# A change to a kernel

A Trainium2 kernel in raw Bass. Each change is traced through the code before it is run; then its result is given, and at the end why.

## The inputs

From the reference program:

~~~python
kernel_name = 'mk_gnn_preln_d4_gnn_r32_31e075'
~~~

The reference program's inputs, by name, type and shape:

~~~text
x: float32 [3125, 128]
src: int32 [50000]
dst: int32 [50000]
L0_gnn_W_lin: float32 [128, 128]
L0_gnn_W_agg: float32 [128, 128]
L1_gnn_W_l1: float32 [256, 128]
L1_gnn_b_l1: float32 [256]
L1_gnn_W_r1: float32 [256, 128]
L1_gnn_W_l2: float32 [256, 256]
L1_gnn_b_l2: float32 [256]
L1_gnn_W_r2: float32 [256, 256]
L1_gnn_res1_W: float32 [256, 128]
L1_gnn_res1_b: float32 [256]
L1_gnn_res2_W: float32 [256, 128]
L1_gnn_res2_b: float32 [256]
L1_gnn_fc1_W: float32 [256, 256]
L1_gnn_fc1_b: float32 [256]
L1_gnn_fc2_W: float32 [256, 256]
L1_gnn_fc2_b: float32 [256]
L1_gnn_fc3_W: float32 [128, 256]
L1_gnn_fc3_b: float32 [128]
L2_gnn_W_self: float32 [128, 128]
L2_gnn_b_self: float32 [128]
L2_gnn_W_nei: float32 [128, 128]
L2_gnn_b_nei: float32 [128]
L3_gnn_W: float32 [128, 128]
L3_gnn_W_self: float32 [128, 128]
L3_gnn_a_in: float32 [4, 64]
L3_gnn_a_out: float32 [4, 64]
L3_gnn_bias: float32 [128]
L3_gnn_ln_gamma: float32 [128]
L3_gnn_ln_beta: float32 [128]
~~~

## The kernel

This version passes the check below. Parts that the changes do not touch are left out, as marked.

~~~python
from contextlib import ExitStack
import numpy as np
import concourse.bass as bass
from concourse import mybir
F32 = mybir.dt.float32
F16 = mybir.dt.float16
BF16 = mybir.dt.bfloat16
I32 = mybir.dt.int32
ALU = mybir.AluOpType
ACT = mybir.ActivationFunctionType
AX_X = mybir.AxisListType.X
P = 128
N_NODES, N_EDGES, D = 3125, 50000, 128
TILES = -(-N_NODES // P)
NP_ = TILES * P
# ... lines 16 to 18 left out
GROUP = 8
SLOTS = 2 * GROUP
LAP = 4
BANDS = 2
BW = NP_ // BANDS
BQ = 4
CELLS = TILES * BANDS
BUCKETS = (TILES, CELLS)
# ... lines 27 to 29 left out
CH = tuple(chunk_bound(b) for b in BUCKETS)
CHUNKS = max(CH)
ST = tuple(c // SLOTS for c in CH)
GR = tuple(c // GROUP for c in CH)
LP = tuple(c // (GROUP * LAP) for c in CH)
SB = (0, ST[0])
GB = (0, GR[0])
CB = (0, CH[0])
LB = (0, LP[0])
# ... lines 39 to 43 left out
HEADS, HD = 4, 32
H1 = 256
SC = 4 * HEADS
SPLIT = 3
ROW_ATT = D + SPLIT * HEADS
RING1 = 3
NEG_BIG = -float(2.0 ** 100)
BANK = 512
DEG_COL = NP_
LAST = BUCKETS[0] - 1
C_ID, C_TRI, C_TRII, C_IOTA, C_ONE, C_PID = 0, 128, 256, 384, 384 + CHUNKS, 384 + CHUNKS + 128
C_PICK = C_PID + 1
C_ALL = C_PICK + HEADS * P
BASE = 8
SIGNS = SPLIT * HEADS + 2 * BASE + BASE // 2
_W = [("L0_lin", D), ("L0_agg", D), ("l1", H1), ("r1", H1), ("l2", 2 * H1), ("r2", 2 * H1), ("res1", H1),
      ("res2", H1), ("fc1", 2 * H1), ("fc2", 2 * H1), ("fc3", 2 * D), ("L2_self", D), ("L2_nei", D),
      ("L3_W", D), ("L3_self", D), ("L3_WT", D)]
W_AT = {}
# ... lines 63 to 78 left out
def gnn_kernel(nc, edges, x_in, consts, steps, weights, bias_cols, bias_rows, attn, out):
    with ExitStack() as ctx:
# ... lines 81 to 86 left out
        PS = ctx.enter_context(nc.psum_tensor("PS", [P, 8 * BANK], F32))
# ... lines 88 to 99 left out
        brow = sb("brow", [P, ROWS, D])
        rowsum = sb("rowsum", [P, D])
        attn_sb = sb("attn_sb", [P, SC])
        Wx = sb("Wx", [P, SC])
        x = sb("x", [P, TILES, D])
        h = sb("h", [P, TILES, D])
        rdeg = sb("rdeg", [P, NP_])
        st = sb("st", [P, 8, TILES])
        parts = sb("parts", [P, 2, TILES, SPLIT * HEADS])
# ... lines 109 to 111 left out
        idx = sb("idx", [P, 2, CHUNKS], I32)
        key = sb("key", [P, 2, CHUNKS])
        tile_off = sb("tile_off", [1, 2, CHUNKS], I32)
        chunk_tile = sb("chunk_tile", [P, 2, CHUNKS], F16)
        tile_sel = sb("tile_sel", [TILES, 2, CHUNKS])
        cnt = sb("cnt", [P, 6, CELLS])
        cnt_i = sb("cnt_i", [P, 2, CELLS], I32)
        col = sb("col", [CELLS, 4])
        col_i = sb("col_i", [CELLS, 2], I32)
        score_buf = sb("score_buf", [P, 2, GROUP, SIGNS], BF16)
        exs = sb("exs", [P, 2, GROUP, SPLIT * HEADS], BF16)
# ... lines 123 to 125 left out
        def view(at, width, rows=P):
            return arena[0:rows, at:at + width]
# ... lines 128 to 135 left out
        def three(a):
            return [a[:, s * NP_ // 2:(s + 1) * NP_ // 2].bitcast(BF16).rearrange("p (t f) -> p t f", t=TILES)
                    for s in range(SPLIT)]
        h_flat = h[:, :, :].rearrange("p t f -> p (t f)")
        narrow = three(view(16000, SPLIT * NP_ // 2))
        wide = (three(view(19200, SPLIT * NP_ // 2)),
# ... lines 142 to 145 left out
        halves = [view(24000 + s * BW // 2, BW // 2).bitcast(F16) for s in range(HALVES)]
        place_at = ((0, 5000, 10000, 20800, 22000, 22200, 22648), (0, 10000, 20000, 21600, 22800, 24800, 25248))
        steps_h = view(26400, BW // 2).bitcast(F16)
        tabs = view(27200, CHUNKS + CELLS, 1).bitcast(I32)
        cell_turn, cell_end = tabs[:, 0:CHUNKS], tabs[:, CHUNKS:CHUNKS + CELLS]
# ... lines 151 to 153 left out
        back_i = view(28512, CH[0]).bitcast(I32)
# ... lines 155 to 158 left out
        dst_in = view(6656, CH[1])
        RING_D, RING_S, RING_A = 4, 2, 4
        oh_d = [view(7200 + s * BW // 2, BW // 2).bitcast(F16) for s in range(RING_D)]
        oh_s = [view(10400 + s * GROUP * P // 2, GROUP * P // 2).bitcast(F16).rearrange("p (c j) -> p c j", j=GROUP)
                for s in range(RING_S)]
        stage = [view(11424 + s * BW // 2, BW // 2).bitcast(F16) for s in range(RING_A)]
# ... lines 165 to 167 left out
        EDGE = [HEADS * c for c in CH]
        RING2 = LAP
        big = view(0, 9 * EDGE[1])
        OH = view(21056, SLOTS * P).rearrange("p (s e) -> p s e", s=SLOTS)
# ... lines 172 to 175 left out
        ring2 = big[:, 0:RING2 * GROUP * ROW_ATT].rearrange("p (b j f) -> p b j f", b=RING2, j=GROUP)
        G_flat = view(18816, SLOTS * ROW_ATT)
        OH_flat = view(21056, SLOTS * P)
        def heads(at, d):
            return big[:, at * EDGE[d]:(at + 1) * EDGE[d]].rearrange("p (h k) -> p h k", h=HEADS)
        def pairs(at, d):
            return big[:, at * EDGE[d]:(at + 2) * EDGE[d]].rearrange("p (q k) -> p q k", q=2 * HEADS)
        mrb = [big[:, 0:3 * e].bitcast(BF16).rearrange("p (s q k) -> p s q k", s=SPLIT, q=2 * HEADS) for e in EDGE]
# ... lines 184 to 187 left out
        exb = [big[:, 6 * e:6 * e + SPLIT * e // 2].bitcast(BF16).rearrange("p (s h k) -> p s h k", s=SPLIT, h=HEADS)
# ... lines 189 to 193 left out
        sE = [a[:, 0:SPLIT * e // 2].bitcast(BF16).rearrange("p (k c) -> p k c", c=SPLIT * HEADS)
              for a, e in ((h[:, :, :].rearrange("p t f -> p (t f)"), EDGE[0]), (W, EDGE[1]))]
        low = [W[:, at:at + c].bitcast(BF16).rearrange("p (k n) -> p k n", n=2) for at, c in ((2688, CH[0]), (3104, CH[1]))]
        high = [W[:, at:at + c // 2].bitcast(BF16) for at, c in ((3552, CH[0]), (3760, CH[1]))]
# ... lines 198 to 201 left out
        ex_at = PS[:, 7 * BANK + P:7 * BANK + P + RING2 * GROUP * HEADS].rearrange("p (k h) -> p k h", h=HEADS)
        OHw = G_flat[:, 0:GROUP * P].bitcast(BF16).rearrange("p (g j e) -> p g j e", g=2, j=GROUP)
        ohT = G_flat[:, 0:LAP * GROUP * P // 2].bitcast(BF16).rearrange("p (g j e) -> p g j e", g=LAP, j=GROUP)
        A = dram("A", [NP_, NP_], F16)
        order0 = dram("order0", [P * CH[0], 1], I32)
        T_att = [dram(f"T_att{d}", [NP_, ROW_ATT]) for d in range(2)]
        spill = dram("spill", [P, sum(CH) * ROW_ATT])
# ... lines 209 to 220 left out
        pads_written, scattered, order0_here = sem("pads_written"), sem("scattered"), sem("order0_here")
        order0_ready = sem("order0_ready")
        apart_ready, apart_seen = sem("apart_ready"), sem("apart_seen")
        src_ready, dst_ready, chunk_done = sem("src_ready"), sem("dst_ready"), sem("chunk_done")
        cell_out, slot_free = sem("cell_out"), sem("slot_free")
# ... lines 226 to 233 left out
        table = {n: sem(f"table_{n}") for n in ("att0", "att1")}
# ... lines 235 to 247 left out
        proj_summed, proj_ready = sem("proj_summed"), sem("proj_ready")
        score_summed, parts_ready = sem("score_summed"), sem("parts_ready")
# ... lines 250 to 254 left out
        scores_here, scores_brought = sem("scores_here"), sem("scores_brought")
        landed1 = [[sem(f"landed1_{b}_{q}") for q in range(2)] for b in range(RING1)]
# ... lines 257 to 261 left out
        back = [sem(f"back{i}") for i in range(RING2)]
        oh_third, oh_cast, scaled_ready = sem("oh_third"), sem("oh_cast"), sem("scaled_ready")
        weighed, weighted_done, den_ready = sem("weighed"), sem("weighted_done"), sem("den_ready")
        x_final, stored = sem("x_final"), sem("stored")
        dve_link = linker(nc.vector, dve_step)
# ... lines 267 to 270 left out
        COUNT, EARLIER, TOTAL, UPTO = SORT, SORT + CELLS, SORT + 2 * CELLS, SORT + 2 * CELLS + 1
        PROD = 4
        def place_views(d):
            m, s, pr, ev, cl, cm, ed = place_at[d]
            c = BUCKETS[d]
            return (view(m, c * EC // 2, EP).bitcast(F16), view(s, c * EC // 2, EP).bitcast(F16),
                    view(pr, PROD * EC, EP).rearrange("p (a b) -> p a b", a=PROD),
                    view(ev, 3 * EC, EP).bitcast(I32).rearrange("p (a b) -> p a b", a=3),
                    view(cl, EC // 2, EP).bitcast(F16), view(cm, CH[d], c),
                    view(ed, 2 * EC, EP).bitcast(I32).rearrange("p (a b) -> p a b", a=2))
        def place_dve(v, d):
# ... lines 282 to 286 left out
            if d == 0:
                dve_link(v.tensor_scalar(ev_i[:, 0, :], dst_i, 7, None, ALU.arith_shift_right))
                dve_link(v.tensor_copy(cell_h, ev_i[:, 0, :]))
            else:
                v.tensor_scalar(ev_i[:, 0, :], src_i, 7, None, ALU.arith_shift_right)
                dve_link(v.tensor_scalar(ev_i[:, 1, :], dst_i, float(BW), None, ALU.is_ge))
                dve_link(v.scalar_tensor_tensor(cell_h, ev_i[:, 0, :], float(BANDS), ev_i[:, 1, :], ALU.mult, ALU.add))
# ... lines 294 to 305 left out
            dve_link(v.tensor_scalar(k_i, n_i, 7, None, ALU.arith_shift_right))
# ... lines 307 to 309 left out
            dve_link(v.tensor_scalar(col_i[0:c, 1:2], col_i[0:c, 0:1], 7, None, ALU.arith_shift_right))
# ... lines 311 to 313 left out
            v.tensor_scalar(past, iota[0:c, 0:CH[d]], col[0:c, 1:2], None, ALU.is_ge).then_inc(bounds_ready, 1)
# ... lines 315 to 319 left out
            cell = PS[:, SORT:SORT + CH[d]]
            if d == 0:
                v.tensor_copy(tile_off[0:1, d, 0:CH[d]], cell[0:1, :])
                dve_link(v.tensor_copy(chunk_tile[:, d, 0:CH[d]], cell))
            else:
                cell_i = idx[:, 1, :]
                dve_link(v.tensor_copy(cell_i, cell))
                dve_link(v.tensor_scalar(cell_turn, cell_i[0:1, :], BANDS - 1, None, ALU.bitwise_and))
                dve_link(v.scalar_tensor_tensor(cell_turn, cell_turn, float(BQ * BANK), cell_i[0:1, :], ALU.mult, ALU.add))
                v.tensor_scalar(cell_turn, cell_turn, 1.0, None, ALU.add)
                v.tensor_copy(cell_end, upto[0:1, :])
                v.tensor_scalar(tile_off[0:1, d, :], cell_i[0:1, :], 1, None, ALU.arith_shift_right)
                dve_link(v.tensor_scalar(key[:, 1, :].bitcast(I32), cell_i, 1, None, ALU.arith_shift_right))
                v.memset(cell_end[:, CELLS - 1:CELLS], CH[d])
                dve_link(v.tensor_copy(chunk_tile[:, d, :], key[:, 1, :].bitcast(I32)))
            v.tensor_scalar(tile_sel[:, d, 0:CH[d]], chunk_tile[0:TILES, d, 0:CH[d]], pid[0:TILES, :], None, ALU.is_equal)
# ... lines 336 to 342 left out
            if d == 0:
                dve_link(v.tensor_scalar(ev_i[:, 0, :], dst_i, P - 1, None, ALU.bitwise_and))
                dve_link(v.tensor_scalar(ev_i[:, 1, :], src_i, 256.0, 1.0, ALU.mult, ALU.add))
                dve_link(v.tensor_tensor(packed, ev_i[:, 0, :], ev_i[:, 1, :], ALU.add))
            else:
                dve_link(v.tensor_scalar(ev_i[:, 0, :], src_i, P - 1, None, ALU.bitwise_and))
                v.tensor_scalar(v1, ev_i[:, 0, :], 1.0, None, ALU.add)
                dve_link(v.scalar_tensor_tensor(v0, ev_i[:, 1, :], -float(BW), dst_i, ALU.mult, ALU.add))
# ... lines 351 to 353 left out
            v.tensor_scalar(ev_i[:, 1, :], ev_i[:, 0, :], 7, None, ALU.arith_shift_right)
            dve_link(v.tensor_scalar(ev_i[:, 2, :], ev_i[:, 0, :], P - 1, None, ALU.bitwise_and))
            if d == 0:
                v.scalar_tensor_tensor(addr, ev_i[:, 2, :], float(CH[0]), ev_i[:, 1, :], ALU.mult, ALU.add) \
# ... lines 358 to 363 left out
        def prod_before(d):
            return CELLS * (1 - d)
# ... lines 366 to 377 left out
        def place_tiles_pe(t, d):
            c = BUCKETS[d]
            t.wait_ge(bounds_ready, d_turn(d))
            t.matmul(PS[:, SORT:SORT + CH[d]], ones[0:c - 1, :], place_views(d)[5][0:c - 1, :],
# ... lines 382 to 389 left out
        def permute_dve(v):
            def group(i, g, first=False):
                if not first:
                    v.wait_ge(perm0_used, 4 * i + g - 3)
                for j in range(U0):
                    c = bass.ds((4 * i + g) * U0 + j, 1)
                    v.tensor_scalar(A0[g][:, j, :], steps_h[0:EP, 0:CH[1]], sort_v[:, 0, c], None, ALU.is_equal)
                    if j < ACT_COLS:
                        last = v.tensor_scalar(eq0[:, g, j, :], steps_h[0:EP, 0:P], sort_v[:, 1, c], None, ALU.is_equal)
                    else:
                        for k in range(2):
                            last = v.tensor_scalar(B0[:, g, j, k, :], steps_h[0:EP, 0:P], sort_v[:, 1, c],
                                                   sort_v[:, 2 + k, c], ALU.is_equal, ALU.mult)
                last.then_inc(eq_ready, 1)
            for g in range(4):
                group(0, g, True)
            with v.Fori(1, LAPS0) as i:
                for g in range(4):
                    group(i, g)
            v.wait_ge(perm0_used, 4 * LAPS0)
            v.tensor_scalar(key[:, 1, :], PS[:, 5 * BANK:5 * BANK + CH[1]], -1.0, None, ALU.add)
            v.tensor_scalar(dst_in, PS[:, 4 * BANK:4 * BANK + CH[1]], -1.0, None, ALU.add).then_inc(sorted_ready, 1)
        def permute_act(a):
            with a.Fori(0, LAPS0) as i:
                for g in range(4):
                    a.wait_ge(eq_ready, 4 * i + g + 1)
                    for j in range(ACT_COLS):
                        for k in range(2):
                            c = bass.ds((4 * i + g) * U0 + j, 1)
                            last = a.activation(B0[:, g, j, k, :], eq0[:, g, j, :], ACT.Copy, scale=sort_v[:, 2 + k, c])
                    last.then_inc(payload_ready, 1)
        def permute_pe(t):
            for k in (4, 5):
                clear_bank(t, k)
            with t.Fori(0, LAPS0) as i:
                for g in range(4):
                    t.wait_ge(payload_ready, 4 * i + g + 1)
                    for j in range(U0):
                        for k in range(2):
                            at = (4 + k) * BANK
                            last = add_to(t, PS[:, at:at + CH[1]], B0[:, g, j, k, :], A0[g][:, j, :])
                    last.then_inc(perm0_used, 1)
        def clear_bank(t, k, n=BANK):
            t.matmul(PS[:, k * BANK:k * BANK + n], zeros[:, 0:P], zeros[:, 0:n], start=True, stop=False,
                     skip_group_check=True)
        def clear_psum(t):
            for k in range(7):
# ... lines 437 to 448 stand in the diff
            def chunk(i, s, first):
                if not first:
                    v.wait_ge(chunk_done, RING_D * i + s - RING_D + 1)
                v.tensor_scalar(oh_d[s], steps_h, dst_in[:, bass.ds(RING_D * i + s, 1)], None, ALU.is_equal) \
                    .then_inc(dst_ready, 1)
            def sources(i, s, first):
                if not first:
                    v.wait_ge(chunk_done, (RING_S * i + s - RING_S + 1) * GROUP)
                c = bass.ds((RING_S * i + s) * GROUP, GROUP)
                v.tensor_tensor(oh_s[s], iota_8, key_h[:, c].unsqueeze(1).to_broadcast([P, P, GROUP]), ALU.is_equal) \
                    .then_inc(src_ready, 1)
            v.wait_ge(sorted_ready, 1)
            v.tensor_copy(iota_8, steps_h[:, 0:P].unsqueeze(2).to_broadcast([P, P, GROUP]))
            dve_link(v.tensor_copy(key_h, key[:, 1, :]))
            per = GROUP // RING_D
            for s in range(RING_S):
                sources(0, s, True)
                for q in range(per):
                    for j in range(RING_D):
                        chunk(s * per + q, j, s == 0 and q == 0)
            with v.Fori(1, GR[1] // RING_S) as i:
                for s in range(RING_S):
                    sources(i, s, False)
                    for q in range(per):
                        for j in range(RING_D):
                            chunk((i * RING_S + s) * per + q, j, False)
        def build_pe(t):
# ... lines 476 to 495 stand in the diff
            for c in range(CELLS):
                end = a.value_load(cell_end[:, c:c + 1], min_val=1, max_val=CH[1])
                a.wait_ge(chunk_done, end)
                if c >= RING_A:
                    a.wait_ge(a_written[c % RING_A], 16 * (c // RING_A))
                    a.wait_ge(cell_counted, c - RING_A + 1)
                s = slot(c % BANDS)
                out_ = stage[c % RING_A].rearrange("p (b n) -> p b n", b=BQ)
                a.copy(out_, s).then_inc(cell_out, 1)
                a.wait_ge(cell_out, c + 1)
                a.activation(s, s, ACT.Copy, scale=0.0).then_inc(slot_free, 1)
        HT_BLOCKS = -(-TILES // 4)
        def count_pool(p):
            p.wait_ge(lo_ready, 1)
            for c in range(CELLS):
                at = dst_sum[:, c % BANDS * BW:(c % BANDS + 1) * BW]
                p.wait_ge(cell_out, c + 1)
                if c < BANDS:
                    p.tensor_copy(at, stage[c % RING_A]).then_inc(cell_counted, 1)
                else:
                    p.wait_ge(cell_counted, c - BANDS + 1)
                    p.tensor_tensor(at, at, stage[c % RING_A], ALU.add).then_inc(cell_counted, 1)
# ... lines 518 to 520 left out
        def dst_degree_pe(t, m):
            if m == 0:
                t.wait_ge(cell_counted, CELLS)
# ... lines 524 to 535 left out
        def build_sp(sp):
            for c in range(CELLS):
                k, b = c // BANDS, c % BANDS
                sp.wait_ge(cell_out, c + 1)
                sp.dma_start(A[k * P:(k + 1) * P, b * BW:(b + 1) * BW], stage[c % RING_A]).then_inc(a_written[c % RING_A], 16)
            for s in range(RING_A):
                sp.wait_ge(a_written[s], 16 * len(range(s, CELLS, RING_A)))
# ... lines 543 to 554 left out
        def halves_sp(sp):
            sp.wait_ge(strip_used, 2 * TILES)
            sp.wait_ge(strip_counted, TILES)
            for n in range(BANDS * TILES):
# ... lines 559 to 561 left out
                sp.dma_start(halves[n % HALVES], A[k * P:(k + 1) * P, b * BW:(b + 1) * BW]) \
                    .then_inc(half_here[n % HALVES], 16)
        def dense_pe(t, n, ready, aside):
            for k in range(TILES):
# ... lines 566 to 568 left out
                for s in range(SPLIT):
                    for a0 in range(0, NP_, BANK):
                        a1 = min(a0 + BANK, NP_)
                        last = t.matmul(PS[:, a0:a1], narrow[s][:, k, :], strips[g % RING][:, a0:a1],
                                        start=(k == 0 and s == 0), stop=(k == TILES - 1 and s == SPLIT - 1),
# ... lines 574 to 627 left out
        def split_need(t, n):
            def ready(k):
                for g, (c0, _) in enumerate(SPLITS):
# ... lines 631 to 660 left out
        def h1_turn_pe(t):
            for n in range(TURNS):
# ... lines 663 to 667 left out
                for k in range(4 * m, min(4 * m + 4, TILES)):
                    at = bank * BANK + (k - 4 * m) * P
                    last = t.transpose(PS[:, at:at + P], h1T[:, c, k * P:(k + 1) * P], ident)
                last.then_inc(h1_turned, 1)
        H1_HI = H1_MID = len(SPLITS)
        def h1_of(n):
# ... lines 674 to 678 left out
            return bank, left, [wide[c][s][:, t0:t1, :] for s in range(SPLIT)]
        def h1_split_act(a):
            def hi(n):
                bank, _, p = h1_of(n)
                a.wait_ge(h1_turned, n + 1)
                a.copy(p[0], bank).then_inc(hi_ready, 1)
            def mid(n):
                _, left, p = h1_of(n)
# ... lines 687 to 693 left out
        def h1_split_dve(v):
# ... lines 695 to 698 left out
            def lo(n):
                _, left, p = h1_of(n)
# ... lines 701 to 708 left out
        def wide_pe(t):
            t.wait_ge(lo_ready, H1_LO + TURNS)
            w = BW // BQ
            for n in range(BANDS * TILES):
                b, k = n // TILES, n % TILES
                t.wait_ge(half_here[n % HALVES], 16 * (n // HALVES + 1))
                for c in range(2):
                    if b and k == 0:
                        t.wait_ge(agg_ready, 2 + c + 1)
                    for s in range(SPLIT):
                        for q in range(BQ):
                            at = (c * BQ + q) * BANK
                            last = t.matmul(PS[:, at:at + w], wide[c][s][:, k, :], halves[n % HALVES][:, q * w:(q + 1) * w],
                                            start=(k == 0 and s == 0), stop=(k == TILES - 1 and s == SPLIT - 1),
# ... lines 723 to 725 left out
        def wide_dve(v):
            for b in range(BANDS):
                v.wait_ge(half_used, (b + 1) * TILES)
                for c in range(2):
                    n = slice(b * BW, (b + 1) * BW)
                    w = BW // BQ
                    v.tensor_tensor(agg2T[:, c, n].rearrange("p (q n) -> p q n", q=BQ), slot(c),
                                    rdeg[:, n].rearrange("p (q n) -> p q n", q=BQ), ALU.mult).then_inc(agg_ready, 1)
        def bc(a, n):
            return a.unsqueeze(2).to_broadcast([P, a.shape[1], n])
        def norm_dve(v, n, relu):
            src = x if relu else h
            dve_link(v.tensor_reduce(st[:, 0, :], src[:, :, :], AX_X, ALU.add))
            dve_link(v.tensor_scalar(st[:, 0, :], st[:, 0, :], 1.0 / D, None, ALU.mult))
            dve_link(v.tensor_tensor(h[:, :, :], src[:, :, :], bc(st[:, 0, :], D), ALU.subtract))
# ... lines 741 to 744 left out
            if relu:
                v.scalar_tensor_tensor(h[:, :, :], h[:, :, :], 0.0, bc(st[:, 3, :], D), ALU.max, ALU.mult) \
                    .then_inc(h_ready, 1)
            else:
                dve_link(v.tensor_tensor(h[:, :, :], h[:, :, :], bc(st[:, 3, :], D), ALU.mult))
        def first_norm(p):
            halves = rdeg[:, :].rearrange("p (t f) -> p t f", t=TILES)
            def fold(src, out):
                w = D // 2
# ... lines 754 to 758 left out
            pool_link(p.tensor_scalar(st[:, 0, :], st[:, 0, :], 1.0 / D, None, ALU.mult))
            pool_link(p.tensor_tensor(h[:, :, :], x[:, :, :], bc(st[:, 0, :], D), ALU.subtract))
# ... lines 761 to 764 left out
            pool_link(p.tensor_tensor(h[:, :, :], h[:, :, :], bc(st[:, 3, :], D), ALU.mult))
            p.nop().then_inc(h_ready, 1)
# ... lines 767 to 772 left out
        def norm_act(a, n):
            a.wait_ge(var_ready, n + 1)
            a.activation(st[:, 2, :], st[:, 1, :], ACT.Sqrt, bias=eps[:, 0:1], scale=1.0 / D).then_inc(std_ready, 1)
# ... lines 776 to 785 left out
        def wt(name, c=0, width=P):
            at = W_AT[name] + c
            return W[:, at:at + width]
# ... lines 789 to 801 left out
        def elu_dve(v, n, X, bname, dest, res=None):
# ... lines 803 to 814 left out
            for ob in range(2):
                at = (4 + 2 * X + ob) * BANK
                c = BCOL[res[0]] + ob
                last = v.scalar_tensor_tensor(dest[:, ob, :], PS[:, at:at + BLK], bcol[:, c:c + 1], e[:, ob, :],
# ... lines 819 to 821 left out
        def cols(i, X):
            return bass.ds(i * (2 * BLK) + X * BLK, BLK)
        def sage1_pe(t):
            with t.Fori(0, PAIRS) as i:
# ... lines 826 to 828 left out
        def chain_pe(t):
            with t.Fori(0, PAIRS) as i:
# ... lines 831 to 843 left out
        def sage1_act(a):
            with a.Fori(0, PAIRS) as i:
                for X in range(2):
                    elu_act(a, 2 * i + 1 + X, X, "b_l1")
        def chain_act(a):
            with a.Fori(0, PAIRS) as i:
# ... lines 850 to 852 left out
        def sage1_dve(v):
            with v.Fori(0, PAIRS) as i:
                for X in range(2):
                    elu_dve(v, 2 * i + 1 + X, X, "b_l1", h1T[:, :, cols(i, X)])
        def chain_dve(v):
            with v.Fori(0, PAIRS) as i:
# ... lines 859 to 866 left out
        def top_act(a, d):
            def bring(i, half):
                n = GB[d] + 2 * i + half
                a.wait_ge(scores_here, n + 1)
                a.wait_ge(sT_summed, n + 1)
                a.copy(score_buf[:, half, :, 0:SPLIT * HEADS], sE[d][:, bass.ds(i * SLOTS + half * GROUP, GROUP), :]) \
                    .then_inc(scores_brought, 1)
            def take(i, half):
                a.wait_ge(sT_summed, 2 + GB[d] + 2 * i + half + 1)
# ... lines 876 to 879 left out
            with a.Fori(0, ST[d] - 1) as i:
# ... lines 881 to 887 left out
        def top_pe(t, d):
            def turn(i, half):
                at = (4 + 2 * half) * BANK
                t.wait_ge(scores_brought, GB[d] + 2 * i + half + 1)
                t.wait_ge(digits_ready, 2 * (GB[d] + 2 * i + half) + 2)
                bank = PS[0:SIGNS, at:at + BANK].bitcast(BF16)
# ... lines 894 to 906 left out
            turn(0, 0)
            with t.Fori(0, ST[d] - 1) as i:
                turn(i, 1)
                mask(i, 0)
                turn(i + 1, 0)
                mask(i, 1)
            turn(ST[d] - 1, 1)
            mask(ST[d] - 1, 0)
            mask(ST[d] - 1, 1)
            t.wait_ge(masked_ready, UNITS * (GB[d] + GR[d]))
            t.drain().then_inc(round_done, 1)
        def top_dve(v, d):
            def digits(i, half):
                c = bass.ds(i * SLOTS + half * GROUP, GROUP)
                to = score_buf[:, half, :, SPLIT * HEADS:]
# ... lines 922 to 928 left out
            def reduce(i, half, units):
                for q in units:
                    v.wait_ge(masked_ready, (2 * (SB[d] + i) + half) * UNITS + q + 1)
                    u = q % 2 * 2
                    v.tensor_reduce(cmax[d][:, u:u + 2, bass.ds(i * SLOTS + half * GROUP + q // 2 * QUAD, QUAD)],
# ... lines 934 to 938 left out
            with v.Fori(0, ST[d] - 1) as i:
# ... lines 940 to 945 left out
        def guard_dve(v, d):
            ct = chunk_tile[:, d, 0:CH[d]]
            v.memset(reset[d][:, 0, 0:1], 0.0)
            v.memset(reset[d][:, 1, CH[d] - 1:CH[d]], 0.0)
            v.tensor_tensor(reset[d][:, 0, 1:CH[d]], ct[:, 1:CH[d]], ct[:, 0:CH[d] - 1], ALU.not_equal)
            dve_link(v.tensor_tensor(reset[d][:, 1, 0:CH[d] - 1], ct[:, 1:CH[d]], ct[:, 0:CH[d] - 1], ALU.not_equal))
# ... lines 952 to 959 left out
            recv = PS[:, 0:4 * BANK].rearrange("p (h k) -> p h k", h=HEADS)[:, :, 0:CH[d]]
# ... lines 961 to 968 left out
            for k in range(SPLIT):
                dve_link(v.tensor_copy(mrb[d][:, k, :, :], mr[d]))
                if k < SPLIT - 1:
                    dve_link(v.tensor_tensor(mr[d], mr[d], mrb[d][:, k, :, :], ALU.subtract))
            v.nop().then_inc(mrb_ready, 1)
            n0 = GB[d]
            def one_hot(i, b):
                n = n0 + LAP * i + b
                v.wait_ge(turned, n + 1)
                c = bass.ds((i * LAP + b) * GROUP, GROUP)
                v.tensor_tensor(eq[:, b % LAP, :, :], steps_at.unsqueeze(1).to_broadcast([P, GROUP, P]),
                                key[:, d, c].unsqueeze(2).to_broadcast([P, GROUP, P]), ALU.is_equal) \
                    .then_inc(oh_again, 1)
            def take(i, b):
                n = n0 + LAP * i + b
                v.wait_ge(er_summed, LAP + n + 1)
                c = bass.ds((i * LAP + b) * GROUP, GROUP)
                at = (4 + b % 2) * BANK
                v.tensor_reduce(er[d][:, :, c].rearrange("p q k -> p k q"),
                                PS[:, at:at + 24 * GROUP].rearrange("p (k s q) -> p k q s", s=SPLIT, q=8), AX_X,
# ... lines 989 to 991 left out
            with v.Fori(0, LP[d] - 1) as i:
# ... lines 993 to 995 left out
            for b in range(LAP):
                if b + AHEAD_OH < LAP:
                    one_hot(LP[d] - 1, b + AHEAD_OH)
                take(LP[d] - 1, b)
            v.wait_ge(er_ready, 2 + GB[d] + GR[d])
# ... lines 1001 to 1004 left out
        def guard_pe(t, d):
            t.wait_ge(reduced, 2 + UNITS * (GB[d] + GR[d]))
            for hd in range(HEADS):
                last = t.matmul(PS[:, hd * BANK:hd * BANK + CH[d]], rT[:, d, hd, :], tile_sel[:, d, 0:CH[d]],
# ... lines 1009 to 1011 left out
            n0 = GB[d]
            def turn(i, b):
# ... lines 1014 to 1020 left out
            def take(i, b):
# ... lines 1022 to 1024 left out
                for j in range(GROUP):
                    at = (4 + b % 2) * BANK + 24 * j
                    k = bass.ds((i * LAP + b) * GROUP + j, 1)
                    last = t.matmul(PS[:, at:at + 24].rearrange("p (s q) -> p s q", s=SPLIT), ohT[:, b, j, :],
                                    mrb[d][:, :, :, k].rearrange("p s q k -> p s (q k)"), start=True, stop=True)
                last.then_inc(er_summed, 1)
            for b in range(AHEAD_T):
                turn(0, b)
            with t.Fori(0, LP[d] - 1) as i:
                for b in range(LAP):
                    turn(i, b + AHEAD_T)
                    take(i, b)
            for b in range(LAP):
                if b + AHEAD_T < LAP:
                    turn(LP[d] - 1, b + AHEAD_T)
                take(LP[d] - 1, b)
        def guard_act(a, d):
            with a.Fori(0, LP[d]) as i:
                for b in range(LAP):
                    n = GB[d] + LAP * i + b
                    a.wait_ge(turned, LAP + n + 1)
                    a.wait_ge(er_summed, n + 1)
                    bank = PS[:, b * BANK:(b + 1) * BANK].bitcast(BF16)
                    a.copy(ohT[:, b, :, :], bank.rearrange("p (j e) -> p j e", j=GROUP)).then_inc(ohT_ready, 1)
            a.wait_ge(arg_ready, d + 1)
            a.activation(ex[d], ex[d], ACT.Exp).then_inc(ex_ready, 1)
        ALL_GROUPS = sum(GR)
        FLYING = 2
        PER = GROUP // FLYING
        def stream_pool(p):
            def gather(n):
# ... lines 1056 to 1063 stand in the diff
                for j in range(GROUP):
                    k = (n - GB[d]) * GROUP + j
                    if n:
                        p.wait_ge(landed1[(n - (j < FLYING)) % RING1][j % FLYING],
                                  16 * (PER * ((n - (j < FLYING)) // RING1) + (j - FLYING) % GROUP // FLYING + 1))
                    elif j >= FLYING:
                        p.wait_ge(landed1[0][j % FLYING], 16 * (j // FLYING))
                    p.indirect_dma_start(out=ring1[:, b, j, :], out_offset=None, in_=T_att[d][:, :],
                                         in_offset=bass.IndirectOffsetOnAxis(ap=idx[:, d, k:k + 1], axis=0)) \
                        .then_inc(landed1[b][j % FLYING], 16)
# ... lines 1074 to 1079 stand in the diff
            for n in range(ALL_GROUPS):
                gather(n)
                if n:
                    keep(n - 1)
            keep(ALL_GROUPS - 1)
        def spill_sp(sp):
            with sp.Fori(0, ALL_GROUPS // RING1) as i:
                for b in range(RING1):
                    for q in range(FLYING):
                        sp.wait_ge(landed1[b][q], 16 * PER * (i + 1))
                    c = bass.ds((i * RING1 + b) * (GROUP * ROW_ATT), GROUP * ROW_ATT)
                    sp.dma_start(spill[:, c], ring1[:, b, :, :].rearrange("p j f -> p (j f)")) \
                        .then_inc(spilled1[b], 16)
        def weighted_dve(v, d):
            v.wait_ge(ex_ready, d + 1)
            rest = ex[d]
            for k in range(SPLIT):
                dve_link(v.tensor_copy(exb[d][:, k, :, :], rest))
                if k < SPLIT - 1:
                    dve_link(v.tensor_tensor(ex_rest[d], rest, exb[d][:, k, :, :], ALU.subtract))
                    rest = ex_rest[d]
            v.nop().then_inc(exb_ready, 1)
            with v.Fori(0, LP[d]) as i:
                v.wait_ge(scaled_ready, GB[d] + RING2 * i + 1)
                k = bass.ds(i * (RING2 * GROUP), RING2 * GROUP)
                v.tensor_copy(ex_at, ex[d][:, :, k].rearrange("p h k -> p k h")).then_inc(ex_here, 1)
                v.wait_ge(ex_here, LB[d] + i + 1)
                for b in range(RING2):
                    half = b % 2
                    n = GB[d] + RING2 * i + b
                    v.wait_ge(weighed, n + RING2 - 1)
                    c = bass.ds((i * RING2 + b) * GROUP, GROUP)
                    v.tensor_tensor(OH[:, half * GROUP:(half + 1) * GROUP, :],
                                    steps_at.unsqueeze(1).to_broadcast([P, GROUP, P]),
                                    key[:, d, c].unsqueeze(2).to_broadcast([P, GROUP, P]), ALU.is_equal) \
                        .then_inc(oh_third, 1)
                    v.wait_ge(back[b], 16 * (LB[d] + i + 1))
                    g = ring2[:, b, :, 0:D].rearrange("p j (h f) -> p j h f", h=HEADS)
                    v.tensor_tensor(g, g, ex_at[:, b * GROUP:(b + 1) * GROUP, :].unsqueeze(3)
                                    .to_broadcast([P, GROUP, HEADS, HD]), ALU.mult).then_inc(scaled_ready, 1)
        def weighted_act(a, d):
            for b in range(RING1):
                a.wait_ge(spilled1[b], 16 * len(range(b, GB[d] + GR[d], RING1)))
            def bring(i, b):
                a.wait_ge(weighed, GB[d] + RING2 * i + b + 1)
                c = bass.ds((GB[d] + i * RING2 + b) * (GROUP * ROW_ATT), GROUP * ROW_ATT)
                a.dma_start(ring2[:, b, :, :].rearrange("p j f -> p (j f)"), spill[:, c]).then_inc(back[b], 16)
            def cast(i, b):
                a.wait_ge(oh_third, GB[d] + RING2 * i + b + 1)
                half = b % 2
                c = bass.ds((i * RING2 + b) * GROUP, GROUP)
                a.copy(exs[:, half, :, :].rearrange("p j (s h) -> p s h j", s=SPLIT), exb[d][:, :, :, c])
                a.copy(OHw[:, half, :, :], OH[:, half * GROUP:(half + 1) * GROUP, :]).then_inc(oh_cast, 1)
            for b in range(RING2 - 1):
                bring(0, b)
            with a.Fori(0, LP[d] - 1) as i:
                for b in range(RING2):
                    cast(i, b)
                    bring(i + 1 if b else i, (b - 1) % RING2)
            for b in range(RING2):
                cast(LP[d] - 1, b)
                if b == 0:
# ... lines 1142 to 1161 stand in the diff
            v.wait_ge(weighted_done, d + 1)
            n = TILES * HEADS
            den = rden[:, 0, :]
            dve_link(v.tensor_reduce(den.rearrange("p (t h) -> p t h", h=HEADS), PS[:, DEG_COL:DEG_COL + SPLIT * n]
                                     .rearrange("p (t s h) -> p t h s", s=SPLIT, h=HEADS), AX_X, ALU.add))
            dve_link(v.tensor_scalar(den, den, 1e-8, None, ALU.add))
            dve_link(v.reciprocal(rden[:, 1, :], den))
            hv = h[:, :, :].rearrange("p t (h f) -> p (t h) f", h=HEADS)
            dve_link(v.tensor_tensor(hv, PS[:, 0:NP_].rearrange("p (n f) -> p n f", f=HD),
                                     rden[:, 1, :].unsqueeze(2).to_broadcast([P, n, HD]), ALU.mult))
            dve_link(v.tensor_tensor(comb, comb, h[:, :, :], ALU.add))
            v.nop().then_inc(den_ready, 1)
        @block.sync
        def _(sp):
# ... lines 1176 to 1179 left out
            with sp.Fori(0, TILES - 1) as i:
                sp.dma_start(x[:, bass.ds(i, 1), :].rearrange("p t f -> p (t f)"), x_in[bass.ds(i * P, P), :]) \
                    .then_inc(loaded_x, 16)
            sp.dma_start(x[0:TAIL, TILES - 1, :], x_in[(TILES - 1) * P:N_NODES, :]).then_inc(loaded_x, 16)
            sp.dma_start(W[:, :], weights).then_inc(loaded_w, 16)
            sp.dma_start(bcol[:, :], bias_cols).then_inc(loaded_b, 16)
            sp.dma_start(brow[:, :, :], bias_rows.unsqueeze(0).to_broadcast([P, ROWS, D])).then_inc(loaded_b, 16)
            sp.dma_start(attn_sb[:, :], attn).then_inc(loaded_b, 16)
            build_sp(sp)
            sp.dma_start(place_views(0)[6], edges.rearrange("k (p j) -> p k j", p=EP)).then_inc(edges_again, 16)
            strips_sp(sp, 0)
            strips_sp(sp, 1)
            halves_sp(sp)
            sp.wait_ge(half_used, BANDS * TILES)
            strips_sp(sp, 2)
# ... lines 1195 to 1206 stand in the diff
                .then_inc(stored, 16)
            sp.dma_start(out[(TILES - 1) * P:N_NODES, :], x[0:TAIL, TILES - 1, :]).then_inc(stored, 16)
            sp.wait_ge(stored, 32)
        @block.gpsimd
        def _(p):
            p.memset(x[:, TILES - 1, :], 0.0).then_inc(x_cleared, 1)
            p.memset(zeros[:, :], 0.0)
            p.memset(eps[:, :], 1e-5).then_inc(zeros_ready, 1)
            pads = view(28800, CH[0]).bitcast(I32)
            pool_link(p.memset(pads, 0))
            p.dma_start(order0.rearrange("(p k) o -> p (k o)", p=P), pads).then_inc(pads_written, 16)
            p.wait_ge(loaded_x, 16 * TILES)
            first_norm(p)
# ... lines 1220 to 1224 left out
            for j in range(EC):
                p.indirect_dma_start(out=order0[:, :], out_offset=bass.IndirectOffsetOnAxis(ap=addr[:, j:j + 1], axis=0),
# ... lines 1227 to 1233 left out
        def _(v):
# ... lines 1235 to 1241 left out
            v.nop().then_inc(placed, 1)
# ... lines 1243 to 1245 left out
            v.wait_ge(chunk_done, CH[1])
# ... lines 1247 to 1251 left out
            dve_link(v.tensor_scalar(idx[:, 1, :], idx[:, 1, :], BANDS - 1, None, ALU.bitwise_and))
            dve_link(v.scalar_tensor_tensor(idx[:, 1, :], idx[:, 1, :], float(BW), dst_in, ALU.mult, ALU.add))
            def row(a):
                return a.unsqueeze(1).to_broadcast([P, TILES, D])
            ps3 = PS[:, 0:NP_].rearrange("p (t f) -> p t f", t=TILES)
            v.wait_ge(edges_again, 16)
            v.wait_ge(pads_written, 16)
            v.wait_ge(cell_counted, CELLS)
# ... lines 1260 to 1264 left out
            v.nop().then_inc(sumsq_ready, 1)
# ... lines 1266 to 1268 left out
            dve_link(v.tensor_tensor(h[:, :, :], ps3, bc(st[:, 6, :], D), ALU.mult))
# ... lines 1270 to 1280 left out
            v.tensor_tensor(h[:, :, :], ps3, row(brow[:, ROW["fc3"], :]), ALU.add).then_inc(z_ready, 1)
# ... lines 1282 to 1289 left out
            dve_link(v.tensor_tensor(h[:, :, :], ps3, row(rowsum[:, :]), ALU.add))
            dve_link(v.scalar_tensor_tensor(x[:, :, :], h[:, :, :], 0.0, x[:, :, :], ALU.max, ALU.add))
            norm_dve(v, 3, True)
            v.wait_ge(hT_ready, HT_DONE + 1)
            v.wait_ge(score_summed, 1)
            v.wait_ge(scattered, 16 * EC)
            dve_link(v.tensor_copy(score[:, :, :], PS[:, 7 * BANK:7 * BANK + TILES * SC]
                                   .rearrange("p (t c) -> p t c", t=TILES)))
            for d in range(2):
                left = score[:, :, 8 * d:8 * d + HEADS]
                kept = rden[:, 0, :].rearrange("p (t h) -> p t h", h=HEADS)
                ph = part_h[:, :].rearrange("p (t h) -> p t h", h=HEADS)
                for k in range(SPLIT):
                    part = parts[:, d, :, k * HEADS:(k + 1) * HEADS]
                    dve_link(v.tensor_copy(ph, left))
                    dve_link(v.tensor_copy(part, ph))
# ... lines 1306 to 1322 stand in the diff
                parts_i = digit_i[:, 1:, 0:CH[d]]
                dve_link(v.tensor_scalar(whole, key[:, d, 0:CH[d]], 1.0, None, ALU.add))
                v.tensor_scalar(parts_i[:, 0, :], whole, BASE - 1, None, ALU.bitwise_and)
                v.tensor_scalar(parts_i[:, 1, :], whole, 3, BASE - 1, ALU.arith_shift_right, ALU.bitwise_and)
                dve_link(v.tensor_scalar(parts_i[:, 2, :], whole, 6, None, ALU.arith_shift_right))
                v.tensor_copy(low[d], parts_i[:, 0:2, :].rearrange("p n k -> p k n"))
                dve_link(v.tensor_copy(high[d], parts_i[:, 2, :]))
            v.wait_ge(rT_summed, 1)
            v.tensor_copy(rT[:, :, :, :],
                          PS[0:TILES, 0:2 * HEADS * P].rearrange("p (d h e) -> p d h e", d=2, h=HEADS)) \
                .then_inc(rT_ready, 1)
            dve_link(v.tensor_copy(steps_at, iota[:, 0:P]))
            v.sem_inc(scaled_ready, 1)
# ... lines 1336 to 1345 left out
            dve_link(v.tensor_tensor(h[:, :, :], h[:, :, :], row(brow[:, ROW["gamma"], :]), ALU.mult))
            dve_link(v.tensor_tensor(h[:, :, :], h[:, :, :], row(brow[:, ROW["beta"], :]), ALU.add))
            v.tensor_tensor(x[:, :, :], x[:, :, :], h[:, :, :], ALU.add).then_inc(x_final, 1)
        @block.tensor
        def _(t):
# ... lines 1351 to 1362 left out
            place_sum_pe(t, 1, 0, CELLS)
# ... lines 1364 to 1366 left out
            t.wait_ge(slot_free, BANDS + CELLS)
# ... lines 1368 to 1406 left out
            t.wait_ge(agg_ready, 2 + 2 * BANDS)
            chain_pe(t)
            t.wait_ge(act_done, 10 + 6 * PAIRS)
            node_major(t, [(agg2T[:, 0, :], wt("fc3", 0)), (agg2T[:, 1, :], wt("fc3", D))], fc3_summed)
# ... lines 1411 to 1418 left out
            t.wait_ge(agg_ready, 2 + 2 * BANDS + 1)
# ... lines 1420 to 1429 left out
            node_major(t, [(hT, wt("L3_W"))], proj_summed)
            t.wait_ge(proj_ready, 1)
            node_major(t, [(hT, wt("L3_self"))], self_summed)
            t.wait_ge(self_ready, 1)
            for d in range(2):
                for hd in range(HEADS):
                    at = (d * HEADS + hd) * P
                    last = t.transpose(PS[0:TILES, at:at + P], score[:, :, 8 * d + HEADS + hd], ident)
# ... lines 1438 to 1442 left out
            t.sem_inc(weighed, RING2)
# ... lines 1444 to 1450 left out
        def _(a):
# ... lines 1452 to 1458 left out
            a.wait_ge(cell_counted, CELLS)
# ... lines 1460 to 1488 left out
def pack_consts():
# ... lines 1490 to 1496 left out
    for part in range(SPLIT):
# ... lines 1498 to 1500 left out
    at = SPLIT * HEADS
    for digit, values in ((node % BASE, BASE), (node // BASE % BASE, BASE), (node // BASE ** 2, BASE // 2)):
        other = np.where(digit[None, :] != np.arange(values)[:, None], NEG_BIG, 0.0)
        c[at:at + values, C_PICK:C_ALL] = np.tile(other, (1, HEADS))
        at += values
    return c
def pack_weights(g):
# ... lines 1508 to 1516 left out
    return np.concatenate([b for n, _ in _W for b in blocks[n]], axis=1)
def pack_bias_cols(g):
    names = {"b_l1": "b_l1", "b_l2": "b_l2", "res1": "res1_b", "res2": "res2_b", "fc1": "fc1_b", "fc2": "fc2_b"}
    c = np.zeros((P, B_ALL), np.float32)
    for n, at in BCOL.items():
        c[:, at:at + 2] = g("L1_gnn_" + names[n]).reshape(2, P).T
# ... lines 1523 to 1530 left out
def kernel(**inp):
# ... lines 1532 to 1536 left out
    rows = ["L1_gnn_fc3_b", "L2_gnn_b_self", "L2_gnn_b_nei", "L3_gnn_bias", "L3_gnn_ln_gamma", "L3_gnn_ln_beta"]
    arrays = {"edges": np.stack([g("src"), g("dst")]), "x_in": g("x"), "consts": pack_consts(),
              "steps": np.tile(np.arange(BW, dtype=np.float16), (P, 1)),
              "weights": pack_weights(g), "bias_cols": pack_bias_cols(g), "bias_rows": np.stack([g(n) for n in rows]),
# ... lines 1541 to 1543 left out
    out = nc.dram_tensor("out", [N_NODES, D], F32, kind="ExternalOutput").ap()
    gnn_kernel(nc, *ap.values(), out)
    r = run_bass_kernel_spmd(nc, [arrays], core_ids=[0])
    return r.results[0]["out"]
~~~

## The check

Each version is built for the chip and then run in the instruction-level simulator with its race detector on. The run must end, and the outputs must be finite and agree with the reference within bounds. A version can fail by a data race, a semaphore race, a deadlock, NaN or inf, wrong values, a read of memory that it has not written, or a refusal by the build. The simulator fills memory that was never written with NaN and refuses most reads of bytes that still belong to an earlier tile.

## Change 1, to the kernel above

~~~diff
--- before.py
+++ after.py
@@ -437,12 +437,10 @@
                 clear_bank(t, k)
         def add_to(t, where, lhsT, rhs):
             return t.matmul(where, lhsT, rhs, start=False, stop=True, skip_group_check=True)
-        def load_row(t, row, least, most):
-            regs = [t.alloc_register(f"off{j}_{nc.next_id()}") for j in range(GROUP)]
-            t.load(regs, row)
+        def register_sets(t):
+            return [[t.alloc_register(f"off{k}_{j}_{nc.next_id()}") for j in range(GROUP)] for k in range(2)]
+        def values(t, regs, least, most):
             return [t.snap(g, min_val=least, max_val=most) for g in regs]
-        def load_tiles(t, d, c):
-            return load_row(t, tile_off[0:1, d, c], 0, TILES - 1)
         def slot(s):
             return PS[:, s * BQ * BANK:(s + 1) * BQ * BANK].rearrange("p (b n) -> p b n", b=BQ)[:, :, 0:BW // BQ]
         def build_dve(v):
@@ -476,20 +474,27 @@
             t.wait_ge(sorted_ready, 1)
             for k in range(2 * BQ):
                 clear_bank(t, k)
-            with t.Fori(0, GR[1] // RING_S) as i:
+            regs = register_sets(t)
+            def group(i, s, following):
+                g = RING_S * i + s
+                turn = values(t, regs[s], 1, BQ * BANK * (BANDS - 1) + CELLS)
+                t.wait_ge(src_ready, g + 1)
+                for j in range(GROUP):
+                    t.wait_ge(slot_free, turn[j] & 63)
+                    t.wait_ge(dst_ready, g * GROUP + j + 1)
+                    for b in range(BQ):
+                        w = BW // BQ
+                        last = add_to(t, PS[:, bass.ds((turn[j] & (BQ * BANK)) + b * BANK, w)], oh_s[s][:, :, j],
+                                      oh_d[j % RING_D][:, b * w:(b + 1) * w])
+                    last.then_inc(chunk_done, 1)
+                    if following and j == GROUP // 2:
+                        t.load(regs[1 - s], cell_turn[:, bass.ds((g + 1) * GROUP, GROUP)])
+            t.load(regs[0], cell_turn[:, 0:GROUP])
+            with t.Fori(0, GR[1] // RING_S - 1) as i:
                 for s in range(RING_S):
-                    g = RING_S * i + s
-                    c = bass.ds(g * GROUP, GROUP)
-                    turn = load_row(t, cell_turn[:, c], 1, BQ * BANK * (BANDS - 1) + CELLS)
-                    t.wait_ge(src_ready, g + 1)
-                    for j in range(GROUP):
-                        t.wait_ge(slot_free, turn[j] & 63)
-                        t.wait_ge(dst_ready, g * GROUP + j + 1)
-                        for b in range(BQ):
-                            w = BW // BQ
-                            last = add_to(t, PS[:, bass.ds((turn[j] & (BQ * BANK)) + b * BANK, w)], oh_s[s][:, :, j],
-                                          oh_d[j % RING_D][:, b * w:(b + 1) * w])
-                        last.then_inc(chunk_done, 1)
+                    group(i, s, True)
+            for s in range(RING_S):
+                group(GR[1] // RING_S - 1, s, s < RING_S - 1)
         def build_act(a):
             a.sem_inc(slot_free, BANDS)
             a.wait_ge(sorted_ready, 1)
@@ -1056,8 +1061,8 @@
                 d, b = int(n >= GR[0]), n % RING1
                 if n == 0:
                     p.wait_ge(order0_ready, 1)
-                    for name in ("att0", "att1"):
-                        p.wait_ge(table[name], 32)
+                if n in (0, GR[0]):
+                    p.wait_ge(table[f"att{d}"], 32)
                 if n >= RING1:
                     p.wait_ge(spilled1[b], 16 * (n // RING1))
                     p.wait_ge(scores_here, n - RING1 + 1)
@@ -1074,6 +1079,8 @@
             def keep(n):
                 d, b = int(n >= GR[0]), n % RING1
                 g = (n - GB[d]) * GROUP
+                if n == 0:
+                    p.wait_ge(table["att1"], 32)
                 for q in range(FLYING):
                     p.wait_ge(landed1[b][q], 16 * PER * (n // RING1 + 1))
                 p.tensor_copy(sE[d][:, g:g + GROUP, :], ring1[:, b, :, D:]).then_inc(scores_here, 1)
@@ -1142,20 +1149,29 @@
                     bring(LP[d] - 1, RING2 - 1)
         def weighted_pe(t, d):
             clear_psum(t)
-            with t.Fori(0, LP[d]) as i:
+            regs = register_sets(t)
+            def fetch(k, g):
+                t.load(regs[k], tile_off[0:1, d, bass.ds(g * GROUP, GROUP)])
+            def group(i, b, following):
+                n = GB[d] + RING2 * i + b
+                tiles = values(t, regs[b % 2], 0, TILES - 1)
+                t.wait_ge(scaled_ready, n + 2)
+                for j in range(GROUP):
+                    s = (b % 2) * GROUP + j
+                    add_to(t, PS[:, bass.ds(tiles[j] * P, P)], OH[:, s, :], ring2[:, b, j, 0:D])
+                if following:
+                    fetch(1 - b % 2, RING2 * i + b + 1)
+                t.wait_ge(oh_cast, n + 1)
+                for j in range(GROUP):
+                    at = bass.ds(tiles[j] * (SPLIT * HEADS) + DEG_COL, SPLIT * HEADS)
+                    last = add_to(t, PS[:, at], OHw[:, b % 2, j, :], exs[:, b % 2, j, :])
+                last.then_inc(weighed, 1)
+            fetch(0, 0)
+            with t.Fori(0, LP[d] - 1) as i:
                 for b in range(RING2):
-                    c = bass.ds((i * RING2 + b) * GROUP, GROUP)
-                    tiles = load_tiles(t, d, c)
-                    n = GB[d] + RING2 * i + b
-                    t.wait_ge(scaled_ready, n + 2)
-                    for j in range(GROUP):
-                        s = (b % 2) * GROUP + j
-                        add_to(t, PS[:, bass.ds(tiles[j] * P, P)], OH[:, s, :], ring2[:, b, j, 0:D])
-                    t.wait_ge(oh_cast, n + 1)
-                    for j in range(GROUP):
-                        at = bass.ds(tiles[j] * (SPLIT * HEADS) + DEG_COL, SPLIT * HEADS)
-                        last = add_to(t, PS[:, at], OHw[:, b % 2, j, :], exs[:, b % 2, j, :])
-                    last.then_inc(weighed, 1)
+                    group(i, b, True)
+            for b in range(RING2):
+                group(LP[d] - 1, b, b < RING2 - 1)
             t.wait_ge(weighed, RING2 + GB[d] + GR[d])
             t.drain().then_inc(weighted_done, 1)
         def weighted_out_dve(v, d):
@@ -1195,12 +1211,12 @@
             sp.wait_ge(scattered, 16 * EC)
             sp.wait_ge(score_summed, 1)
             sp.dma_start(back_i, order0.rearrange("(p k) o -> p (k o)", p=P)).then_inc(order0_here, 16)
-            sp.wait_ge(proj_ready, 1)
-            sp.wait_ge(parts_ready, 1)
             for d in range(2):
                 rows = T_att[d].rearrange("(t p) f -> p t f", p=P)
+                sp.wait_ge(parts_ready, d + 1)
+                sp.dma_start(rows[:, :, D:], parts[:, d, :, :]).then_inc(table[f"att{d}"], 16)
+                sp.wait_ge(proj_ready, 1)
                 sp.dma_start(rows[:, :, 0:D], h[:, :, :]).then_inc(table[f"att{d}"], 16)
-                sp.dma_start(rows[:, :, D:], parts[:, d, :, :]).then_inc(table[f"att{d}"], 16)
             spill_sp(sp)
             sp.wait_ge(x_final, 1)
             sp.dma_start(out[0:(TILES - 1) * P, :].rearrange("(t p) f -> p t f", p=P), x[:, 0:TILES - 1, :]) \
@@ -1306,17 +1322,18 @@
                     if k < SPLIT - 1:
                         dve_link(v.tensor_tensor(kept, left, part, ALU.subtract))
                         left = kept
-            v.nop().then_inc(parts_ready, 1)
-            v.wait_ge(proj_summed, 1)
-            v.tensor_copy(h[:, :, :], ps3).then_inc(proj_ready, 1)
+                v.nop().then_inc(parts_ready, 1)
+                if d == 0:
+                    v.wait_ge(order0_here, 16)
+                    k0 = idx[:, 0, 0:CH[0]]
+                    dve_link(v.tensor_scalar(k0, back_i, 255, None, ALU.bitwise_and))
+                    dve_link(v.tensor_scalar(key[:, 0, 0:CH[0]], k0, -1.0, None, ALU.add))
+                    v.tensor_scalar(k0, back_i, 8, None, ALU.arith_shift_right).then_inc(order0_ready, 1)
+                    v.wait_ge(proj_summed, 1)
+                    v.tensor_copy(h[:, :, :], ps3).then_inc(proj_ready, 1)
             v.wait_ge(self_summed, 1)
             dve_link(v.tensor_tensor(comb, ps3, row(brow[:, ROW["L3_bias"], :]), ALU.add))
             v.nop().then_inc(self_ready, 1)
-            v.wait_ge(order0_here, 16)
-            k0 = idx[:, 0, 0:CH[0]]
-            dve_link(v.tensor_scalar(k0, back_i, 255, None, ALU.bitwise_and))
-            dve_link(v.tensor_scalar(key[:, 0, 0:CH[0]], k0, -1.0, None, ALU.add))
-            v.tensor_scalar(k0, back_i, 8, None, ALU.arith_shift_right).then_inc(order0_ready, 1)
             v.tensor_copy(figures, iota[:, 0:BASE])
             for d in range(2):
                 whole = digit_i[:, 0, 0:CH[d]]
~~~

### Trace

1. Hunks in the diff's order.
 - `load_row` and `load_tiles` go. `register_sets` (two sets of 8 PE registers) and `values` (snap) come in.
 - `build_pe`: `cell_turn` is loaded one group ahead, and the last lap is peeled. It touches `regs`, `src_ready`, `dst_ready`, `slot_free`, `chunk_done` and PS banks 0 to 7.
 - `gather`: `att0` is waited for at n = 0 and `att1` at n = GR[0].
 - `keep`: a wait for `att1` at n = 0.
 - `weighted_pe`: `tile_off` is prefetched, and the last lap is peeled.
 - SP: parts columns are written before `h` columns, with `parts_ready` waited for at d + 1.
 - DVE: `parts_ready` rises once per d. The `back_i` decoding and the projection copy move between d = 0 and d = 1.

2. Sizes. `low` starts at 2688 and 3104, so CH[0] = 416. `high` starts at 3552, so CH[1] = 448. GR is (52, 56), LP is (13, 14), and EDGE is (1664, 1792). `Fori(0, GR[1] // RING_S - 1)` runs i = 0..26 and the peeled lap is i = 27. Together that is 28 laps of 2 groups, 56 groups, 448 increments of `chunk_done`, which is what `v.wait_ge(chunk_done, CH[1])` asks for.

3. Are the right registers read in `build_pe`? Before the loop, `t.load(regs[0], cell_turn[:, 0:GROUP])`.
 - Group 0 (i = 0, s = 0) snaps set 0. After j = 4 it loads set 1 from columns 8:16.
 - Group 1 snaps set 1 and loads set 0 from 16:24.
 - i = 13, s = 1 is g = 27. It loads set 0 from (27 + 1) * 8 = 224, which group 28 uses.
 - i = 26, s = 1 is g = 53. It loads set 0 from 432:440.
 - Peeled g = 54 loads set 1 from 440:448; peeled g = 55 loads nothing.
 No column reaches 448. The set rewritten is never the set that `turn` came from, so j = 5..7 keep their values whether or not snap copies. A fresh snap is taken in each traced group, which is what makes a rewritten register a value again.

4. Is `cell_turn` written before the first load? The load follows `t.wait_ge(sorted_ready, 1)`, as the old one did. Its writers in `place_dve` precede that increment on DVE, with linked instructions between. `cell_turn` sits at 27200 in the arena; the printed build-time areas (`stage` from 11424, four times 800 columns, and `steps_h` to 27200) do not touch it. Reading half a group earlier crosses no writer.

5. Do the waits in `group` keep their order? `src_ready` g + 1, `slot_free`, then `dst_ready` 8g + j + 1 are unchanged. A load between j = 4 and j = 5 waits on no semaphore, so no cycle appears.

6. `weighted_pe`, d = 0. `fetch(0, 0)` loads set 0.
 - Trip i = 0: b = 0 uses set 0 and fetches set 1 for group 1. b = 3 uses set 1 and fetches set 0 for group 4.
 - Trip i = 11, b = 3 fetches group 48. The peeled lap i = 12 covers 48..51, and b = 3 does not fetch.
 The fetch comes between the feature matmuls and the denominator matmuls, and both use `tiles` from the other set. Increments of `weighed` are 52, plus `t.sem_inc(weighed, RING2)`: the final wait of 4 + 0 + 52 is met. For d = 1 there are 13 trips and one peeled lap, 56 groups, giving 4 + 52 + 56. `tile_off[0:1, d]` was written in the placing stage and has no printed later writer.

7. Registers. Explicit ones fall from 16 + 32 + 32 to 16 * 3 = 48. The peeled laps trace more snaps: 32 against 16 in `build_pe`, and 64 against 32 for each d in `weighted_pe`. Whether snapped registers are reused is not printed. At one time the live need is about 16 plus 8 and temporaries. This is a small build risk, not a finding.

8. DVE order after the move. For d = 0 the last part copy is linked, so the `nop` increments `parts_ready` after the data has landed. Then comes `v.wait_ge(order0_here, 16)`. SP issues that DMA after `scattered` and `score_summed`, both of which DVE has already passed, so nothing is circular. `k0` and `key` are written with links, and the last shift reads only `back_i`. `key[:, 0]` is read later by the digits, linked. Then come `proj_summed`, the copy into `h`, and `proj_ready`. The d = 1 parts use `score`, `rden`, `part_h` and `parts[:, 1]`, while PE reads only the right halves of `score` for its transposes. `rden` and `part_h` are indexed like tensors of their own; their declarations are left out.

9. SP order. `parts_ready` 1, DMA of parts 0, `proj_ready`, DMA of `h`; then `parts_ready` 2, DMA of parts 1, DMA of `h`. Each table semaphore gets 32, and only the full 32 is waited for, which suits the Trainium skill's page "DMA: Bandwidth & Descriptors": only the full count says that all data has landed. The two column ranges of one table are disjoint. DVE writes `parts[:, 1]` while SP reads `parts[:, 0]`, also disjoint.

10. Can Pool overwrite `h` while SP still reads it for att1? `sE[0]` lies in `h` (2496 of 3200 columns). Its first write is in `keep(0)`, which now waits `table["att1"]` at 32 first. The loop runs gather(0), gather(1), keep(0), so both early gathers write only `ring1` and read `T_att[0]`, guarded by att0 at 32. gather(52) waits for att1 itself. SP reaches att1 from DVE's second `parts_ready`, which needs nothing from Pool's `gather` or `keep`, so there is no deadlock.

11. What did the removed ordering protect besides `h`? `order0_ready` used to follow `self_summed`. As far as the printed lines show, gather(0) may now write `ring1` while PE still multiplies `hT` by `L3_self` and DVE writes `comb`. Does `ring1` overlap `hT`? Both definitions are left out. `ring1` needs 3 * 8 * 140 = 3360 columns. `comb` stays live through the stream in the old order too, so it must be clear of `ring1`. `hT` is the one area whose separation the printed lines do not show. No printed line makes them overlap, so this stays an open risk. W is safe: Pool writes `sE[1]` into columns 0:2688 only from n = 52, and L3_self begins at 3968.

12. Does the early decoding meet another user of `back_i`, `idx[:, 0]` or `key[:, 0]`? `back_i` is read after its own DMA's semaphore, and Pool reads `idx[:, 0]` after `order0_ready`, whose increment sits on the last writing instruction.

13. Weighing. Counts, register alternation and table waits all agree. The riskiest new access that can be checked is `keep(0)` writing over `h`, closed by `p.wait_ge(table["att1"], 32)`. What remains is the unseen placement of `ring1` against `hT`, a possible race, and after it the snap count. The forecast is a pass.

Verdict before the run: it passes the check (chance of passing: 79 in 100).

### Result

The version passed the check. It also gave the right result on a Trainium2 chip.

## Why change 1 passed

A near version failed with a data race:

~~~text
RaceCondition: Single-core race (core 0)
WRITE(h) without proper synchronization with prior op READ(h) that updates table_att1 to 32, but this WRITE only waited on table_att1 >= 0. The prior op is SDMA packets on HWDGE queue of SP (qSPDynamicHW) engines 0,1,2,3,4,5,6,7,8,9,10,11,12,13,14,15 (#212 on engine 0).
Prior Instruction I-463 :  SP DMACopy wait:S[proj_ready]>=1 out=[dt.float32@T_att1_set:[[140, 128], [17920, 25], [1, 128]]] in=[dt.float32@h_set:[[3200, 128], [128, 25], [1, 128]]] queue=qSPDynamicHW mode=Copy oob_is_err=True cce_op=AluOpType.bypass single_packet=False ant_dge_precooked=True  update:S[table_att1]+=16
[cut]
~~~

From that version to this one:

~~~diff
--- before.py
+++ after.py
@@ -1080,4 +1080,6 @@
                 d, b = int(n >= GR[0]), n % RING1
                 g = (n - GB[d]) * GROUP
+                if n == 0:
+                    p.wait_ge(table["att1"], 32)
                 for q in range(FLYING):
                     p.wait_ge(landed1[b][q], 16 * PER * (n // RING1 + 1))
~~~

The easiest place to break is Pool's first write into `h`. `sE[0]` is a view of `h`, and SP reads all of `h` twice, once for each table. Of the two table semaphores, `gather(0)` and `gather(1)` need only `att0`, so Pool can reach `keep(0)` while SP's second read of `h`, for `T_att[1]`, is still in flight.

The added lines `if n == 0:` and `p.wait_ge(table["att1"], 32)` in `keep` close this. 32 is the full count of the two DMAs on that semaphore, and the Trainium skill's page "DMA: Bandwidth & Descriptors" says that only the full increment means all data has landed. The wait sits before the first `p.tensor_copy(sE[d][:, g:g + GROUP, :], ...)`, and later `keep` calls follow it on the same engine.

The near version lacks just these two lines. Its message names I-463, the SP DMA from `h` to `T_att1`, and a write of `h` that "only waited on table_att1 >= 0". The writer is not named; it is likely the `tensor_copy` of `keep(0)`. The `att1` wait in `gather` comes only at n = GR[0] = 52, far too late. The rule, that an engine's write must be ordered after a DMA's outstanding read of the same bytes, comes from the message.

The trace in hindsight. The forecast was right. Step 10 decided it: 3 * 1664 / 2 = 2496 columns of `sE[0]` lie in the 3200 of `h`, the order is gather(0), gather(1), keep(0), and the wait stands before the write. The near version's race confirms that the line is needed.

One sentence of step 11 claims too much: it calls `hT` the one area whose separation from `ring1` is not shown. The d = 1 parts now use `rden` and `part_h` while `gather(0)` may write `ring1`, and their declarations are left out too, as step 8 says. The 56 groups, 448 chunks, final waits of 56 and 112, 48 registers and the 3968 start of L3_self all recount.

Step 7 rested on unprinted snap reuse; the build accepted it. Steps 8 and 11 rested on left-out declarations of `rden`, `part_h`, `ring1` and `hT`. The simulator reported no race there; that report settles nothing about the chip, where the run shows only a right result.

To carry over. When a wait for several DMAs is split so that a consumer starts after the first table, list every buffer those DMAs read and find its next writer, through aliases such as `sE[0]` in `h`. That writer, when it is an engine's own instruction, must be ordered after those reads, as Pool is here by its waits for the full counts.
